# A change to a kernel

A Trainium2 kernel in Tile for eight cores. Each change is traced through the code before it is run; then its result is given, and at the end why.

## The inputs

From the reference program:

~~~python
kernel_name = 'mk_seq_preln_d1_jaxref_r4_a8d051'
~~~

The reference program's inputs, by name, type and shape, before any split over the cores:

~~~text
L0_attn_x: bfloat16 [4, 2048, 256]
L0_attn_ln_g: bfloat16 [256]
L0_attn_ln_b: bfloat16 [256]
L0_attn_h1_w1: bfloat16 [256, 1024]
L0_attn_h1_b1: bfloat16 [1024]
L0_attn_h1_w2: bfloat16 [1024, 256]
L0_attn_h1_b2: bfloat16 [256]
L0_attn_h2_w1: bfloat16 [256, 1024]
L0_attn_h2_b1: bfloat16 [1024]
L0_attn_h2_w2: bfloat16 [1024, 256]
L0_attn_h2_b2: bfloat16 [256]
L0_attn_fm_w1: bfloat16 [256, 1024]
L0_attn_fm_b1: bfloat16 [1024]
L0_attn_fm_w2: bfloat16 [1024, 256]
L0_attn_fm_b2: bfloat16 [256]
L0_ffn_routing_W: bfloat16 [8, 256]
L0_ffn_expert_bias: bfloat16 [8]
L0_ffn_sW1: bfloat16 [256, 128]
L0_ffn_sb1: bfloat16 [128]
L0_ffn_sW2: bfloat16 [128, 256]
L0_ffn_sb2: bfloat16 [256]
L0_ffn_rW1: bfloat16 [8, 256, 128]
L0_ffn_rb1: bfloat16 [8, 128]
L0_ffn_rW2: bfloat16 [8, 128, 256]
L0_ffn_rb2: bfloat16 [8, 256]
~~~

## The kernel

This version passes the check below.

~~~python
import numpy as np
import concourse.tile as tile
from concourse import bass, mybir
from concourse.libnrt import PhysicalAddress, get_dma_mask_from_physical, logical_to_physical_core_id
F32 = mybir.dt.float32
BF16 = mybir.dt.bfloat16
ACTF = mybir.ActivationFunctionType
ALU = mybir.AluOpType
ENG = mybir.EngineType
GROUPS = [list(range(8))]
EPS = 1e-5
NODE = 128
PHYS = [[logical_to_physical_core_id(lg, par, trn_type="TRN2") for lg in range(NODE)] for par in range(2)]
LOGICAL = [{ph: lg for lg, ph in enumerate(m)} for m in PHYS]
def input_shard_spec():
    return {"L0_attn_x": (("core_a", "core_b"), "hbm", None)}
def point_to_point(tc, cc, sem, dst_of, src, target_of, ranks_of):
    for arm in tc.SwitchCoreId([ENG.Pool], n=4 * NODE):
        par = arm.node_id_4 & 1
        lg = LOGICAL[par][arm.pa.phys]
        rank = lg % 8
        phys = lambda r: PHYS[par][lg - rank + r]
        t = target_of(rank)
        if t is not None:
            pa = PhysicalAddress.from_phys(phys(t))
            cc.remote_dma(dst_of(rank), src, remote_sem=sem, pid=pa.pnc, routing_id=arm.pa.rid,
                          dma_engine_mask=get_dma_mask_from_physical(phys(rank), phys(t)))
        else:
            cc.wait_entry_barrier(synchronizes=[src])
        senders = ranks_of(rank)
        if senders:
            inc = sum(bin(get_dma_mask_from_physical(phys(s), phys(rank))).count("1") for s in senders)
            cc.wait_inc(sem, inc, acquire=[dst_of(s) for s in senders])
def kernel(tc, ins, outs):
    nc = tc.nc
    x_d = ins["L0_attn_x"].rearrange("a t d -> (a t) d")
    out_d = outs[0].rearrange("b s d -> (b s) d")
    D, DI, T, NT, C, NC = 256, 1024, 1024, 8, 512, 2
    TPC = C // 128
    g = lambda k: ins["L0_" + k][:]
    with (
        tc.sbuf_pool(name="const", bufs=1) as cp,
        tc.sbuf_pool(name="work", bufs=2) as wp,
        tc.psum_pool(name="psum", bufs=1) as pp,
        tc.manual_schedule(engines={ENG.PE, ENG.Activation}),
    ):
        x_sb = cp.tile([128, NT, D], BF16, name="x_sb")
        def load_x(lo, hi, eng=None):
            (eng or nc.sync).dma_start(out=x_sb[:, lo:hi, :],
                                       in_=x_d[128 * lo : 128 * hi, :].rearrange("(j p) d -> p j d", p=128))
        load_x(0, 2)
        load_x(2, 4)
        load_x(4, 8)
        rows_a = cp.tile([12, 128], BF16, name="rows_a")
        def load_row(eng, r, k, n):
            eng.dma_start(out=rows_a[r : r + n, :], in_=g(k).rearrange("(n p) -> n p", p=128))
        nc.scalar.preload_act_table_set("gelu_and_others")
        load_row(nc.scalar, 0, "attn_ln_g", 2)
        load_row(nc.scalar, 2, "attn_ln_b", 2)
        load_row(nc.gpsimd, 4, "attn_h2_b1", 8)
        def follow(inst, behind):
            tc.add_manual_dep(inst.ins, behind.ins.name, mybir.DependencyInfo(mybir.DependencyClass.NoSync, mybir.DependencyReason.DATA))
            return inst
        w1, w2 = {}, {}
        def load_w1(nm):
            w1[nm] = cp.tile([128, 2, DI], BF16, name=f"w1_{nm}")
            nc.sync.dma_start(out=w1[nm][:], in_=g(f"attn_{nm}_w1").rearrange("(k p) n -> p k n", p=128))
        def load_w2(nm):
            w2[nm] = cp.tile([128, 8, D], BF16, name=f"w2_{nm}")
            nc.sync.dma_start(out=w2[nm][:], in_=g(f"attn_{nm}_w2").rearrange("(k p) n -> p k n", p=128))
        warm = cp.tile([128, C], BF16, name="warm")
        nc.vector.memset(warm[:], 0.0)
        ident = cp.tile([128, 128], BF16, name="ident")
        nc.gpsimd.memset(ident[:], 1.0)
        nc.gpsimd.affine_select(out=ident[:], in_=ident[:], pattern=[[-1, 128]], compare_op=ALU.is_equal,
                                fill=0.0, base=0, channel_multiplier=1)
        mhalf = cp.tile([128, 8], F32, name="mhalf")
        nc.gpsimd.memset(mhalf[:], -0.5)
        def ps_misc(shape, dt, name):
            return pp.tile(shape, dt, name=name, tag="misc", bufs=2)
        def ps_l1(name):
            return pp.tile([128, C], F32, name=name, tag="l1", bufs=4)
        def ps_acc(name):
            return pp.tile([128, 2, D], F32, name=name, tag="acc", bufs=2)
        wps = ps_misc([128, C], F32, "wps")
        ca_ps = ps_misc([128, 12], BF16, "ca_ps")
        for i in range(10):
            nc.tensor.matmul(wps[:], lhsT=warm[:, 0:128], rhs=warm[:], start=True, stop=True)
            if i == 7:
                nc.tensor.transpose(ca_ps[:], rows_a[:], ident[0:12, 0:12])
        ca = cp.tile([128, 12], F32, name="ca")
        load_w1("h2")
        def bcast(nm, vec):
            t = cp.tile([128, D], BF16, name=nm)
            nc.sync.dma_start(out=t[:], in_=vec.unsqueeze(0).to_broadcast([128, D]))
            return t
        load_w2("h2")
        g_bc = bcast("g_bc", g("attn_ln_g"))
        b_bc = bcast("b_bc", g("attn_ln_b"))
        h2b2_bc = bcast("h2b2_bc", g("attn_h2_b2"))
        NB = 28
        rows = cp.tile([NB, 128], BF16, name="rows")
        ofs = {}
        r = 0
        for k, n in (("attn_h1_b1", 8), ("attn_h1_b2", 2), ("attn_fm_b1", 8), ("ffn_sb1", 1), ("ffn_rb1", 8)):
            v = g(k)
            if len(v.shape) == 1:
                v = v.rearrange("(n p) -> n p", p=128)
            nc.sync.dma_start(out=rows[r : r + n, :], in_=v)
            ofs[k] = r
            r += n
        NB_USED = r
        rw_rows = cp.tile([8, D], BF16, name="rw_rows")
        nc.sync.dma_start(out=rw_rows[:], in_=g("ffn_routing_W"))
        load_w1("h1")
        load_w2("h1")
        fmb2_bc = bcast("fmb2_bc", g("attn_fm_b2"))
        pid = nc.sync.partition_id()
        load_w1("fm")
        load_w2("fm")
        ew1 = cp.tile([128, 2, 9, 128], BF16, name="ew1")
        for k in range(2):
            nc.sync.dma_start(out=ew1[:, k, 0:8, :], in_=g("ffn_rW1")[:, 128 * k : 128 * k + 128, :].rearrange("e p h -> p e h"))
        nc.sync.dma_start(out=ew1[:, :, 8, :], in_=g("ffn_sW1").rearrange("(k p) h -> p k h", p=128))
        ew2 = cp.tile([128, 9, D], BF16, name="ew2")
        nc.sync.dma_start(out=ew2[:, 0:8, :], in_=g("ffn_rW2").rearrange("e p d -> p e d"))
        nc.sync.dma_start(out=ew2[:, 8, :], in_=g("ffn_sW2"))
        eb2 = cp.tile([128, D], BF16, name="eb2")
        dmask = cp.tile([128, 128], BF16, name="dmask")
        ebias = cp.tile([128, 8], BF16, name="ebias")
        nc.sync.dma_start(out=ebias[:], in_=g("ffn_expert_bias").unsqueeze(0).to_broadcast([128, 8]))
        cf_pad = [cp.tile([128, TPC, 128], BF16, name=f"cf_pad{c}") for c in range(NC)]
        S_in = cp.tile([128, 2 * D], BF16, name="S_in")
        PIECES = [(j, 1) for j in range(NT)]
        every = [cp.tile([128, 7, n * D], BF16, name=f"every{j}") for j, n in PIECES]
        def clear_buffers(behind):
            follow(nc.vector.memset(S_in[:], 0.0), behind)
            for t in cf_pad:
                follow(nc.vector.memset(t[:], 0.0), behind)
                nc.vector.memset(t[:, :, 8:9], 1.0)
        def late_constants(behind):
            follow(nc.gpsimd.memset(dmask[:], 1.0), behind)
            nc.gpsimd.affine_select(out=dmask[:], in_=dmask[:], pattern=[[1, 128]], compare_op=ALU.is_ge,
                                    fill=0.0, base=0, channel_multiplier=-1)
            follow(nc.gpsimd.memset(eb2[:], 0.0), behind)
            nc.sync.dma_start(out=eb2[0:8, :], in_=g("ffn_rb2"))
            nc.sync.dma_start(out=eb2[8:9, :], in_=g("ffn_sb2").unsqueeze(0))
        def mean_var(src, name):
            n = len(src)
            mv = wp.tile([128, n, 2], F32, name="mv_" + name)
            sts = []
            for s in src:
                sts.append(wp.tile([128, 6], F32, name="st_" + name, bufs=4))
                nc.vector.bn_stats(out=sts[-1][:], in_=s)
            for j in range(n):
                nc.vector.bn_aggr(out=mv[:, j, :], in_=sts[j][:])
            return mv
        def stats(src, name):
            n = len(src)
            mv = mean_var(src, name)
            rs = wp.tile([128, n], F32, name="rs_" + name)
            nc.vector.tensor_scalar(out=rs[:], in0=mv[:, :, 1], scalar1=EPS, scalar2=None, op0=ALU.add)
            pows.append(nc.gpsimd.tensor_tensor(out=rs[:], in0=rs[:], in1=mhalf[:, 0:n], op=ALU.pow))
            return mv, rs
        def norm(out, src, mean, rstd, eng=None):
            (eng or nc.vector).tensor_scalar(out=out, in0=src, scalar1=mean, scalar2=rstd, op0=ALU.subtract, op1=ALU.mult)
        evacs = []
        pows = []
        def transpose_cols(dst, src_tiles, lo, affine=False, on_act=()):
            w = 128 * len(src_tiles)
            for k in range(2):
                tp = ps_misc([128, C], BF16, "tp")
                for j, s in enumerate(src_tiles):
                    nc.tensor.transpose(tp[:, 128 * j : 128 * j + 128], s[:, 128 * k : 128 * k + 128], ident[:])
                o = dst[:, k, lo : lo + w]
                if k in on_act:
                    if affine:
                        nc.scalar.activation(out=o, in_=tp[:, 0:w], func=ACTF.Identity, scale=ca[:, k : k + 1], bias=ca[:, 2 + k : 3 + k])
                    else:
                        nc.scalar.copy(out=o, in_=tp[:, 0:w])
                elif affine:
                    evacs.append(nc.vector.tensor_scalar(out=o, in0=tp[:, 0:w], scalar1=ca[:, k : k + 1], scalar2=ca[:, 2 + k : 3 + k],
                                                         op0=ALU.mult, op1=ALU.add))
                else:
                    nc.vector.tensor_copy(out=o, in_=tp[:, 0:w])
        def keep_warm(n):
            ps = ps_l1("l1_w")
            for _ in range(n):
                nc.tensor.matmul(ps[:], lhsT=warm[:, 0:128], rhs=warm[:], start=True, stop=True)
        cols = cp.tile([128, NB], F32, name="cols")
        def col(k, i):
            if k == "attn_h2_b1":
                return ca[:, 4 + i : 5 + i]
            return cols[:, ofs[k] + i : ofs[k] + i + 1]
        def mlp_l1(nm, rhsT, c, h=None, lo=0, hi=C, hooks={}, ms=range(8)):
            if h is None:
                h = wp.tile([128, 9, C], BF16, name="h", bufs=3)
            for m in ms:
                ps = ps_l1("l1")
                for k in range(2):
                    nc.tensor.matmul(ps[:, lo:hi], lhsT=w1[nm][:, k, 128 * m : 128 * m + 128], rhs=rhsT[:, k, c * C + lo : c * C + hi],
                                     start=(k == 0), stop=(k == 1))
                nc.scalar.activation(out=h[:, m, lo:hi], in_=ps[:, lo:hi], func=ACTF.Gelu, bias=col(f"attn_{nm}_b1", m))
                if m in hooks:
                    hooks[m]()
            return h
        def l2_pair(h, wt, jj, evac, ks=range(8), pre=None, between=None):
            ps = ps_acc("acc")
            for q in range(2):
                i = 2 * jj + q
                first = True
                if pre is not None:
                    pre(ps[:, q, :], i)
                    first = False
                for k in ks:
                    nc.tensor.matmul(ps[:, q, :], lhsT=h[:, k, 128 * i : 128 * i + 128], rhs=wt[:, k, :], start=first, stop=(k == ks[-1]))
                    first = False
                if q == 0 and between is not None:
                    between()
            evac(jj, ps)
        def l2_quad(h, wt, evac, ks=range(8), hooks={}):
            pss = [ps_acc("accq") for _ in range(2)]
            for k in ks:
                for i in range(TPC):
                    nc.tensor.matmul(pss[i // 2][:, i % 2, :], lhsT=h[:, k, 128 * i : 128 * i + 128], rhs=wt[:, k, :],
                                     start=(k == ks[0] and i % 2 == 0), stop=(k == ks[-1]), skip_group_check=True)
                if k in hooks:
                    hooks[k]()
            for jj in range(2):
                evac(jj, pss[jj])
        xh = cp.tile([128, NT, D], BF16, name="xh")
        n_tok = cp.tile([128, NT, D], BF16, name="n_tok")
        nT = cp.tile([128, 2, T], BF16, name="nT")
        xhb = cp.tile([128, NT, D], BF16, name="xhb")
        base = cp.tile([128, NT, D], BF16, name="base")
        mvx = cp.tile([128, NT, 2], F32, name="mvx")
        zs = {}
        rsx = {}
        def first_stats(lo, hi):
            n = hi - lo
            sts = []
            for j in range(lo, hi):
                sts.append(wp.tile([128, 6], F32, name="st_x", bufs=4))
                nc.vector.bn_stats(out=sts[-1][:], in_=x_sb[:, j, :])
            for j in range(lo, hi):
                nc.vector.bn_aggr(out=mvx[:, j, :], in_=sts[j - lo][:])
            rs = wp.tile([128, n], F32, name=f"rs_first{lo}", bufs=1)
            nc.vector.tensor_scalar(out=rs[:], in0=mvx[:, lo:hi, 1], scalar1=1.0 + EPS, scalar2=EPS * EPS, op0=ALU.mult, op1=ALU.add)
            rsx[lo] = rs
            return nc.gpsimd.tensor_tensor(out=rs[:], in0=rs[:], in1=mhalf[:, 0:n], op=ALU.pow)
        def first_norm(lo, hi):
            for i, j in enumerate(range(lo, hi)):
                z = wp.tile([128, D], BF16, name="z", bufs=8)
                norm(z[:], x_sb[:, j, :], mvx[:, j, 0:1], rsx[lo][:, i : i + 1])
                zs[j] = z
        def first_T(lo, hi):
            transpose_cols(nT, [zs[j] for j in range(lo, hi)], 128 * lo, True, on_act=(1,))
        def n_tokens(behind):
            for j in range(NT):
                follow(nc.gpsimd.tensor_tensor(out=n_tok[:, j, :], in0=zs[j][:], in1=g_bc[:], op=ALU.mult), behind)
                nc.gpsimd.tensor_tensor(out=n_tok[:, j, :], in0=n_tok[:, j, :], in1=b_bc[:], op=ALU.add)
        rs_xh = cp.tile([128, NT], F32, name="rs_xh")
        def xh_pow():
            nc.vector.tensor_scalar(out=rs_xh[:], in0=mvx[:, :, 1], scalar1=EPS, scalar2=None, op0=ALU.add)
            nc.gpsimd.tensor_tensor(out=rs_xh[:], in0=rs_xh[:], in1=mhalf[:, 0:NT], op=ALU.pow)
        def xh_norm():
            for j in range(NT):
                norm(xh[:, j, :], x_sb[:, j, :], mvx[:, j, 0:1], rs_xh[:, j : j + 1])
        def residuals():
            for j in range(NT):
                nc.gpsimd.tensor_tensor(out=xhb[:, j, :], in0=xh[:, j, :], in1=b_bc[:], op=ALU.add)
            for j in range(NT):
                nc.gpsimd.tensor_tensor(out=base[:, j, :], in0=x_sb[:, j, :], in1=xh[:, j, :], op=ALU.add)
                nc.gpsimd.tensor_tensor(out=base[:, j, :], in0=base[:, j, :], in1=fmb2_bc[:], op=ALU.add)
        W2t = cp.tile([128, NT, D], BF16, name="W2t", tag="W2t_out")
        W2T = cp.tile([128, 2, T], BF16, name="W2T")
        W1T = cp.tile([128, 2, T], BF16, name="W1T")
        w2_done = []
        def w2_evac(c):
            def f(jj, ps):
                j = TPC * c + 2 * jj
                w2_done.append(nc.vector.tensor_tensor(out=W2t[:, j : j + 2, :], in0=ps[:], in1=h2b2_bc[:].unsqueeze(1).to_broadcast([128, 2, D]), op=ALU.add))
            return f
        P = [cp.tile([128, 2, D], F32, name=f"P{i}") for i in range(3)]
        S_tot = cp.tile([128, 2 * D], BF16, name="S_tot")
        def state(u):
            ps = ps_acc("acc_s")
            for k in range(2):
                for i in range(2):
                    j = 2 * u + i
                    nc.tensor.matmul(ps[:, k, :], lhsT=W2t[:, j, 128 * k : 128 * k + 128], rhs=n_tok[:, j, :],
                                     start=(i == 0), stop=(i == 1))
            if u == 0:
                nc.vector.tensor_copy(out=P[0][:], in_=ps[:])
            elif u < 3:
                nc.vector.tensor_tensor(out=P[u][:], in0=ps[:], in1=P[u - 1][:], op=ALU.add)
            else:
                nc.vector.tensor_tensor(out=S_tot[:].rearrange("p (a b) -> p a b", a=2), in0=ps[:], in1=P[2][:], op=ALU.add)
        def w1_l2(h, c):
            pss = [ps_acc("acc_w1")[:].rearrange("p a b -> p (a b)") for _ in range(2)]
            def mm(m, k):
                nc.tensor.matmul(pss[m], lhsT=w2["h1"][:, k, 128 * m : 128 * m + 128], rhs=h[:, k, 0:C], start=(k == 0), stop=(k == 7))
            def evac(m):
                o = W1T[:, m, c * C : (c + 1) * C]
                nc.scalar.activation(out=o, in_=pss[m], func=ACTF.Identity, bias=col("attn_h1_b2", m))
            for m, ks in ((0, range(0, 6)), (1, range(0, 4)), (0, range(6, 8)), (1, range(4, 8))):
                for k in ks:
                    mm(m, k)
            evac(0)
            evac(1)
        gt = cp.tile([128, NT, D], BF16, name="gt")
        uT = cp.tile([128, 2, T], BF16, name="uT")
        Sp = [cp.tile([128, 2, D], BF16, name=f"Sp{i}") for i in range(4)]
        def attn_scores(c):
            W3 = {}
            pss = [ps_l1("l1_w3") for _ in range(2)]
            for k in range(2):
                for u in range(2):
                    for i in range(2):
                        j, w = TPC * c + 2 * u + i, 256 - 128 * i
                        nc.tensor.matmul(pss[u][:, 256 * i : 256 * i + w], lhsT=W2T[:, k, 128 * j : 128 * j + 128], rhs=W1T[:, k, 128 * j : 128 * j + w],
                                         start=(k == 0 and i == 0), stop=(k == 1), skip_group_check=True)
            for u in range(2):
                t = wp.tile([128, 3, 128], BF16, name="W3s", bufs=4)
                p3 = pss[u][:, 0:384].rearrange("p (a b) -> p a b", a=3)
                nc.vector.tensor_tensor(out=t[:, 0::2, :], in0=p3[:, 0::2, :], in1=dmask[:].unsqueeze(1).to_broadcast([128, 2, 128]), op=ALU.mult)
                nc.scalar.copy(out=t[:, 1, :], in_=p3[:, 1, :])
                W3[u] = t
            return W3
        def attn_out(c, W3):
            for jj in range(TPC // 2):
                ps = ps_acc("acc_t")
                j = TPC * c + 2 * jj
                for q in range(2):
                    for k in range(2):
                        nc.tensor.matmul(ps[:, q, :], lhsT=W1T[:, k, 128 * (j + q) : 128 * (j + q) + 128], rhs=Sp[2 * c + jj][:, k, :],
                                         start=(q == 0 and k == 0), stop=False, skip_group_check=True)
                for q in range(2):
                    for s in range(q + 1):
                        m = 2 if s == 1 else q
                        nc.tensor.matmul(ps[:, q, :], lhsT=W3[jj][:, m, :], rhs=n_tok[:, j + s, :], start=False, stop=(s == q), skip_group_check=True)
                nc.scalar.activation(out=gt[:, TPC * c + 2 * jj : TPC * c + 2 * jj + 2, :], in_=ps[:], func=ACTF.Gelu)
        us = {}
        def chain1(c, jj):
            j = TPC * c + 2 * jj
            mv, rs = stats([gt[:, j + i, :] for i in range(2)], "t")
            x1 = wp.tile([128, 2, D], BF16, name="x1", bufs=4)
            yield
            for i in range(2):
                norm(x1[:, i, :], gt[:, j + i, :], mv[:, i, 0:1], rs[:, i : i + 1])
            nc.vector.tensor_tensor(out=x1[:], in0=x1[:], in1=g_bc[:].unsqueeze(1).to_broadcast([128, 2, D]), op=ALU.mult)
            yield
            nc.vector.tensor_tensor(out=x1[:], in0=x1[:], in1=xhb[:, j : j + 2, :], op=ALU.add)
            mv, rs = stats([x1[:, i, :] for i in range(2)], "x1")
            yield
            for i in range(2):
                u = wp.tile([128, D], BF16, name="u", bufs=8)
                norm(u[:], x1[:, i, :], mv[:, i, 0:1], rs[:, i : i + 1])
                us[j + i] = u
            yield
        x2 = cp.tile([128, NT, D], BF16, name="x2")
        xnT = cp.tile([128, 2, T], BF16, name="xnT")
        xs = {}
        def x2_evac(c, behind=None):
            def f(jj, ps):
                j = TPC * c + 2 * jj
                t = nc.vector.tensor_tensor(out=x2[:, j : j + 2, :], in0=ps[:], in1=base[:, j : j + 2, :], op=ALU.add)
                if behind is not None:
                    follow(t, behind)
            return f
        def chain2(c, jj):
            j = TPC * c + 2 * jj
            mv, rs = stats([x2[:, j + i, :] for i in range(2)], "x2")
            yield
            for i in range(2):
                t = wp.tile([128, D], BF16, name="xn", bufs=8)
                norm(t[:], x2[:, j + i, :], mv[:, i, 0:1], rs[:, i : i + 1])
                xs[j + i] = t
            yield
        rwT = cp.tile([128, 2, 8], BF16, name="rwT")
        def router(c):
            lp = ps_misc([128, TPC, 8], F32, "lp")
            for i in range(TPC):
                j = TPC * c + i
                for k in range(2):
                    nc.tensor.matmul(lp[:, i, :], lhsT=xnT[:, k, 128 * j : 128 * j + 128], rhs=rwT[:, k, :], start=(k == 0), stop=(k == 1))
            yield
            lg = wp.tile([128, TPC, 8], F32, name="lg")
            nc.vector.tensor_tensor(out=lg[:], in0=lp[:], in1=ebias[:].unsqueeze(1).to_broadcast([128, TPC, 8]), op=ALU.add)
            sp = wp.tile([128, TPC, 8], F32, name="sp")
            nc.vector.tensor_scalar(out=sp[:], in0=lg[:], scalar1=20.0, scalar2=None, op0=ALU.min)
            nc.scalar.activation(out=sp[:], in_=sp[:], func=ACTF.Exp)
            nc.scalar.activation(out=sp[:], in_=sp[:], func=ACTF.Ln, bias=1.0)
            yield
            nc.vector.scalar_tensor_tensor(out=sp[:], in0=sp[:], scalar=2.0 ** -64, in1=lg[:], op0=ALU.max, op1=ALU.max)
            nc.scalar.activation(out=sp[:], in_=sp[:], func=ACTF.Ln)
            act = wp.tile([128, TPC, 8], F32, name="act")
            nc.scalar.activation(out=act[:], in_=sp[:], func=ACTF.Exp, scale=0.5)
            yield
            m8 = wp.tile([128, TPC, 8], F32, name="m8")
            rep = wp.tile([128, TPC, 8], F32, name="rep")
            for i in range(TPC):
                nc.vector.max(out=m8[:, i, :], in_=lg[:, i, :])
            nc.vector.memset(m8[:, :, 2:8], -3.0e38)
            yield
            for i in range(TPC):
                nc.vector.match_replace(out=rep[:, i, :], in_to_replace=m8[:, i, :], in_values=lg[:, i, :], imm_value=-3.2e38)
            nc.vector.tensor_tensor(out=rep[:], in0=rep[:], in1=lg[:], op=ALU.not_equal)
            yield
            cfp = cf_pad[c][:].rearrange("p i (q e) -> p i q e", q=4)[:, :, :, 0:8]
            nc.vector.tensor_tensor(out=cfp, in0=act[:].unsqueeze(2).to_broadcast([128, TPC, 4, 8]),
                                    in1=rep[:].unsqueeze(2).to_broadcast([128, TPC, 4, 8]), op=ALU.mult)
            yield
        def router_T(c):
            cp_ps = ps_misc([128, C], BF16, "cp_ps")
            for i in range(TPC):
                nc.tensor.transpose(cp_ps[:, 128 * i : 128 * i + 128], cf_pad[c][:, i, :], ident[:])
            cfT = wp.tile([128, C], BF16, name="cfT")
            nc.vector.tensor_copy(out=cfT[:], in_=cp_ps[:])
            return cfT
        EXPERTS = [8] + list(range(8))
        def moe_l1(c, e, silus, lo=0, hi=C):
            ps = ps_l1("l1_e")
            w = hi - lo
            for k in range(2):
                nc.tensor.matmul(ps[:, 0:w], lhsT=ew1[:, k, e, :], rhs=xnT[:, k, c * C + lo : c * C + hi], start=(k == 0), stop=(k == 1))
            b = col("ffn_sb1", 0) if e == 8 else col("ffn_rb1", e)
            nc.scalar.activation(out=silus[:, e, :], in_=ps[:, 0:w], func=ACTF.Silu, bias=b)
        bcs = {}
        def spread(cfT, half, *es):
            for e in es:
                bc = wp.tile([128, C // 2], BF16, name="bc", bufs=12)
                nc.vector.stream_shuffle(out=bc[:].bitcast(F32), in_=cfT[:, C // 2 * half : C // 2 * half + C // 2].bitcast(F32), mask=[e] * 32)
                bcs[e] = bc
        def weigh(h, *es, eng=None):
            for e in es:
                (eng or nc.vector).tensor_tensor(out=h[:, e, :], in0=h[:, e, :], in1=bcs[e][:], op=ALU.mult)
        out_sb = cp.tile([128, NT, D], BF16, name="out_sb", tag="W2t_out")
        out_v = out_d.rearrange("(r j p) d -> p r j d", r=8, p=128)
        def gather(cc, piece):
            j, n = PIECES[piece]
            point_to_point(tc, cc, cc.sems[1 + piece], lambda r: every[piece][:, r - 1, :],
                           out_sb[:, j : j + n, :].rearrange("p a b -> p (a b)"),
                           lambda r: 0 if r else None, lambda r: range(1, 8) if r == 0 else ())
            with tc.If(pid == 0):
                for q in range(n):
                    nc.sync.dma_start(out=out_v[:, 0, j + q, :], in_=out_sb[:, j + q, :])
                    nc.sync.dma_start(out=out_v[:, 1:8, j + q, :], in_=every[piece][:, :, q * D : (q + 1) * D])
        def moe_out(j, n, ps):
            nc.vector.tensor_tensor(out=out_sb[:, j : j + n, :], in0=ps, in1=x2[:, j : j + n, :], op=ALU.add)
        with tc.manual_schedule(engines={ENG.DVE, ENG.Pool}):
            first_stats(0, 2)
            first_stats(2, 4)
            first_norm(0, 2)
            nc.vector.tensor_copy(out=ca[:], in_=ca_ps[:])
            first_norm(2, 4)
            first_T(0, 4)
            first_stats(4, 6)
            last_pow = first_stats(6, 8)
            first_norm(4, 6)
            first_norm(6, 8)
            xh_pow()
            h2 = [mlp_l1("h2", nT, 0, hooks={6: lambda: first_T(4, 8)})]
            xh_norm()
        n_tokens(last_pow)
        clear_buffers(evacs[-1])
        late_constants(last_pow)
        h2.append(mlp_l1("h2", nT, 1))
        cols_ps = ps_misc([128, NB], BF16, "cols_ps")
        nc.tensor.transpose(cols_ps[:, 0:NB_USED], rows[0:NB_USED, :], ident[0:NB_USED, 0:NB_USED])
        nc.vector.tensor_copy(out=cols[:, 0:NB_USED], in_=cols_ps[:, 0:NB_USED])
        rwT_ps = ps_misc([128, 2, 8], BF16, "rwT_ps")
        for k in range(2):
            nc.tensor.transpose(rwT_ps[:, k, :], rw_rows[:, 128 * k : 128 * k + 128], ident[0:8, 0:8])
        nc.vector.tensor_copy(out=rwT[:], in_=rwT_ps[:])
        for jj in range(2):
            l2_pair(h2[0], w2["h2"], jj, w2_evac(0))
        h1 = [mlp_l1("h1", nT, 0)]
        for jj in range(2):
            l2_pair(h2[1], w2["h2"], jj, w2_evac(1))
        W2T_half = lambda lo: transpose_cols(W2T, [W2t[:, j, :] for j in range(lo, lo + 2)], 128 * lo, on_act=(0, 1))
        for u in range(4):
            state(u)
            if u < 3:
                W2T_half(2 * u)
        with tc.collective(replica_groups=GROUPS, shared_outs=[S_in[:]] + [e[:] for e in every], sems=1 + len(PIECES)) as cc:
            point_to_point(tc, cc, cc.sems[0], lambda r: S_in[:], S_tot[:],
                           lambda r: r + 1 if r % 2 == 0 else None, lambda r: (r - 1,) if r % 2 else ())
            w1_l2(h1[0], 0)
            W2T_half(6)
            residuals()
            W3a = attn_scores(0)
            nc.vector.tensor_copy(out=Sp[0][:].rearrange("p a b -> p (a b)"), in_=S_in[:])
            for u in range(3):
                nc.vector.tensor_tensor(out=Sp[u + 1][:], in0=S_in[:].rearrange("p (a b) -> p a b", a=2), in1=P[u][:], op=ALU.add)
            attn_out(0, W3a)
            h1.append(mlp_l1("h1", nT, 1))
            w1_l2(h1[1], 1)
            for jj in range(2):
                for _ in chain1(0, jj):
                    pass
            uT_of = lambda j: transpose_cols(uT, [us[j + i] for i in range(2)], 128 * j, True, on_act=(1,))
            uT_of(0)
            W3b = attn_scores(1)
            uT_of(2)
            attn_out(1, W3b)
            xnT_of = lambda c, on_act: transpose_cols(xnT, [xs[j] for j in range(TPC * c, TPC * c + TPC)], C * c, on_act=on_act)
            with tc.manual_schedule(engines={ENG.DVE, ENG.Pool}):
                hf = [mlp_l1("fm", uT, 0)]
                c0, c1 = chain1(1, 0), chain1(1, 1)
                for step in (c0, c1, c0, c0, c1, c0, c1):
                    next(step)
                def first_half():
                    uT_of(4)
                    next(c1)
                pa = []
                l2_quad(hf[0], w2["fm"], lambda jj, ps: pa.append(ps), hooks={3: first_half})
                H = C // 2
                hb = wp.tile([128, 9, C], BF16, name="h", bufs=3)
                fm_b = lambda half, ms: mlp_l1("fm", uT, 1, h=hb, lo=H * half, hi=H * half + H, ms=ms)
                x0, x1 = chain2(0, 0), chain2(0, 1)
                x2_evac(0)(0, pa[0])
                next(x0)
                fm_b(0, range(4))
                uT_of(6)
                fm_b(0, range(4, 8))
                x2_evac(0)(1, pa[1])
                next(x1)
                next(x0)
                next(x1)
                fm_b(1, range(4))
                ps = ps_acc("acc")
                def fm_l2(i, ks):
                    for k in ks:
                        nc.tensor.matmul(ps[:, i, :], lhsT=hb[:, k, 128 * i : 128 * i + 128], rhs=w2["fm"][:, k, :], start=(k == 0 and i == 0), stop=(k == 7), skip_group_check=True)
                fm_l2(0, range(4))
                fm_b(1, (4, 5))
                fm_l2(0, range(4, 8))
                fm_b(1, (6, 7))
                nc.scalar.preload_act_table_set("natural_log_exp_and_others")
                xnT_of(0, ())
                fm_l2(1, range(8))
                ra = router(0)
                next(ra)
                next(ra)
                x2_evac(1)(0, ps)
                next(ra)
                y0, y1 = chain2(1, 0), chain2(1, 1)
                next(y0)
                next(ra)
                next(ra)
                l2_pair(hb, w2["fm"], 1, x2_evac(1))
                next(ra)
                next(y0)
                hA = wp.tile([128, 9, C], BF16, name="h", bufs=3)
                hB = [wp.tile([128, 9, H], BF16, name="h_half", bufs=2) for _ in range(2)]
                hA_half = [hA[:, :, H * u : H * u + H] for u in range(2)]
                cfT = [None, None]
                for e in EXPERTS[0:4]:
                    moe_l1(0, e, hA)
                next(y1)
                cfT[0] = router_T(0)
                for e in EXPERTS[4:9]:
                    moe_l1(0, e, hA)
                spread(cfT[0], 0, 0, 1, 2)
                weigh(hA_half[0], 1, eng=nc.gpsimd)
                next(y1)
                weigh(hA_half[0], 0, 2)
                spread(cfT[0], 0, 3, 4)
                weigh(hA_half[0], 3, eng=nc.gpsimd)
                xnT_of(1, ())
                weigh(hA_half[0], 4)
                nc.scalar.preload_act_table_set("natural_log_exp_and_others")
                def moe_bias(c, ps, i, start):
                    nc.tensor.matmul(ps, lhsT=cfT[c][:, 128 * i : 128 * i + 128], rhs=eb2[:], start=start, stop=False, skip_group_check=True)
                def moe_mm(ps, jj, es):
                    for e in es:
                        for q in range(2):
                            i = 2 * jj + q
                            nc.tensor.matmul(ps[:, q, :], lhsT=hA[:, e, 128 * i : 128 * i + 128], rhs=ew2[:, e, :],
                                             start=(e == 8 and q == 0), stop=(e == 7), skip_group_check=True)
                        if e == 8:
                            for q in range(2):
                                moe_bias(0, ps[:, q, :], 2 * jj + q, False)
                def moe_pair_out(ps, jj):
                    for q in range(2):
                        moe_out(2 * jj + q, 1, ps[:, q : q + 1, :])
                        gather(cc, 2 * jj + q)
                pm = ps_acc("acc_m")
                moe_mm(pm, 0, (8,))
                rb = router(1)
                next(rb)
                next(rb)
                spread(cfT[0], 0, 5, 6, 7)
                weigh(hA_half[0], 6, 7)
                weigh(hA_half[0], 5, eng=nc.gpsimd)
                moe_mm(pm, 0, range(0, 8))
                lo_l1 = lambda n0, n1: [moe_l1(1, e, hB[0], 0, H) for e in EXPERTS[n0:n1]]
                next(rb)
                next(rb)
                next(rb)
                next(rb)
                moe_pair_out(pm, 0)
                lo_l1(0, 4)
                cfT[1] = router_T(1)
                spread(cfT[0], 1, 0, 1, 2, 3)
                weigh(hA_half[1], 0, 2)
                weigh(hA_half[1], 1, 3, eng=nc.gpsimd)
                spread(cfT[0], 1, 4, 5, 6, 7)
                weigh(hA_half[1], 4, 6, 7)
                weigh(hA_half[1], 5, eng=nc.gpsimd)
                pm = ps_acc("acc_m")
                moe_mm(pm, 1, (8, 0))
                lo_l1(4, 6)
                moe_mm(pm, 1, (1, 2, 3))
                lo_l1(6, 8)
                moe_mm(pm, 1, (4, 5, 6, 7))
                lo_l1(8, 9)
                spread(cfT[1], 0, 0, 1, 2, 3)
                weigh(hB[0], 1, eng=nc.gpsimd)
                weigh(hB[0], 0, 2)
                moe_pair_out(pm, 1)
                weigh(hB[0], 3)
                spread(cfT[1], 0, 4, 5, 6, 7)
                weigh(hB[0], 4, 5, 6, 7)
                def out_tile(i):
                    ps = ps_acc("acc_f")
                    moe_bias(1, ps[:, 0, :], i, True)
                    for e in EXPERTS:
                        nc.tensor.matmul(ps[:, 0, :], lhsT=hB[i // 2][:, e, 128 * (i % 2) : 128 * (i % 2) + 128], rhs=ew2[:, e, :], start=False, stop=(e == EXPERTS[-1]), skip_group_check=True)
                    moe_out(TPC + i, 1, ps[:, 0:1, :])
                    gather(cc, TPC + i)
                hi_l1 = lambda n0, n1: [moe_l1(1, e, hB[1], H, C) for e in EXPERTS[n0:n1]]
                hi_l1(0, 4)
                spread(cfT[1], 1, 0, 1, 2, 3)
                weigh(hB[1], 0, 1)
                out_tile(0)
                hi_l1(4, 9)
                weigh(hB[1], 2)
                spread(cfT[1], 1, 4, 5, 6, 7)
                weigh(hB[1], 3, 4, 5, 6, 7)
                for i in range(1, TPC):
                    out_tile(i)
~~~

## The check

Each version is built for the chip and then run in the instruction-level simulator with its race detector on. The run must end, and the outputs must be finite and agree with the reference within bounds. A version can fail by a data race, a semaphore race, a deadlock, NaN or inf, wrong values, a read of memory that it has not written, or a refusal by the build. The simulator fills memory that was never written with NaN and refuses most reads of bytes that still belong to an earlier tile. Tile gives a tile its slot at its first write; tiles of one tag take their slots in the order in which the code first writes them, while other ready work may be reordered; a deadlock over slots is found when the kernel is built.

## Change 1, to the kernel above

~~~diff
--- before.py
+++ after.py
@@ -411,12 +411,12 @@
             nc.vector.tensor_tensor(out=cfp, in0=act[:].unsqueeze(2).to_broadcast([128, TPC, 4, 8]),
                                     in1=rep[:].unsqueeze(2).to_broadcast([128, TPC, 4, 8]), op=ALU.mult)
             yield
-        def router_T(c):
+        def router_T(c, on_act=False):
             cp_ps = ps_misc([128, C], BF16, "cp_ps")
             for i in range(TPC):
                 nc.tensor.transpose(cp_ps[:, 128 * i : 128 * i + 128], cf_pad[c][:, i, :], ident[:])
             cfT = wp.tile([128, C], BF16, name="cfT")
-            nc.vector.tensor_copy(out=cfT[:], in_=cp_ps[:])
+            (nc.scalar.copy if on_act else nc.vector.tensor_copy)(out=cfT[:], in_=cp_ps[:])
             return cfT
         EXPERTS = [8] + list(range(8))
         def moe_l1(c, e, silus, lo=0, hi=C):
@@ -591,38 +591,38 @@
                 rb = router(1)
                 next(rb)
                 next(rb)
-                spread(cfT[0], 0, 5, 6, 7)
+                spread(cfT[0], 0, 5, 6)
+                weigh(hA_half[0], 5, eng=nc.gpsimd)
+                next(rb)
+                spread(cfT[0], 0, 7)
                 weigh(hA_half[0], 6, 7)
-                weigh(hA_half[0], 5, eng=nc.gpsimd)
                 moe_mm(pm, 0, range(0, 8))
+                moe_pair_out(pm, 0)
                 lo_l1 = lambda n0, n1: [moe_l1(1, e, hB[0], 0, H) for e in EXPERTS[n0:n1]]
+                lo_l1(0, 4)
+                spread(cfT[0], 1, 0, 1, 2, 3)
+                weigh(hA_half[1], 1, 3, eng=nc.gpsimd)
+                weigh(hA_half[1], 0, 2)
+                spread(cfT[0], 1, 4, 5, 6, 7)
+                weigh(hA_half[1], 5, eng=nc.gpsimd)
+                weigh(hA_half[1], 4, 6, 7)
                 next(rb)
                 next(rb)
                 next(rb)
-                next(rb)
-                moe_pair_out(pm, 0)
-                lo_l1(0, 4)
-                cfT[1] = router_T(1)
-                spread(cfT[0], 1, 0, 1, 2, 3)
-                weigh(hA_half[1], 0, 2)
-                weigh(hA_half[1], 1, 3, eng=nc.gpsimd)
-                spread(cfT[0], 1, 4, 5, 6, 7)
-                weigh(hA_half[1], 4, 6, 7)
-                weigh(hA_half[1], 5, eng=nc.gpsimd)
                 pm = ps_acc("acc_m")
-                moe_mm(pm, 1, (8, 0))
+                moe_mm(pm, 1, (8,))
                 lo_l1(4, 6)
-                moe_mm(pm, 1, (1, 2, 3))
-                lo_l1(6, 8)
-                moe_mm(pm, 1, (4, 5, 6, 7))
-                lo_l1(8, 9)
+                moe_mm(pm, 1, (0, 1, 2))
+                lo_l1(6, 9)
+                moe_mm(pm, 1, (3, 4, 5, 6, 7))
+                cfT[1] = router_T(1, on_act=True)
+                moe_pair_out(pm, 1)
                 spread(cfT[1], 0, 0, 1, 2, 3)
-                weigh(hB[0], 1, eng=nc.gpsimd)
+                weigh(hB[0], 1, 3, eng=nc.gpsimd)
                 weigh(hB[0], 0, 2)
-                moe_pair_out(pm, 1)
-                weigh(hB[0], 3)
                 spread(cfT[1], 0, 4, 5, 6, 7)
-                weigh(hB[0], 4, 5, 6, 7)
+                weigh(hB[0], 5, eng=nc.gpsimd)
+                weigh(hB[0], 4, 6, 7)
                 def out_tile(i):
                     ps = ps_acc("acc_f")
                     moe_bias(1, ps[:, 0, :], i, True)
@@ -633,11 +633,11 @@
                 hi_l1 = lambda n0, n1: [moe_l1(1, e, hB[1], H, C) for e in EXPERTS[n0:n1]]
                 hi_l1(0, 4)
                 spread(cfT[1], 1, 0, 1, 2, 3)
-                weigh(hB[1], 0, 1)
+                weigh(hB[1], 1, 3, eng=nc.gpsimd)
+                weigh(hB[1], 0, 2)
                 out_tile(0)
                 hi_l1(4, 9)
-                weigh(hB[1], 2)
                 spread(cfT[1], 1, 4, 5, 6, 7)
-                weigh(hB[1], 3, 4, 5, 6, 7)
+                weigh(hB[1], 4, 5, 6, 7)
                 for i in range(1, TPC):
                     out_tile(i)
~~~

### Trace

1. The diff, hunk by hunk.
 - `router_T` gains `on_act`. The copy of `cp_ps` (tag "misc", 2 bufs, PSUM) into `cfT` may run on ScalarE.
 - In the first-chunk tail, `spread(cfT[0], 0, 5, 6, 7)` is split, one `next(rb)` moves ahead of `moe_mm(pm, 0, range(0, 8))`, and `moe_pair_out(pm, 0)` and `lo_l1(0, 4)` come earlier. The `hA_half[1]` weighing precedes the last three `next(rb)`. The `moe_mm(pm, 1, ...)` groups become (8,), (0,1,2), (3..7), with `lo_l1` calls (4,6) and (6,9).
 - `cfT[1] = router_T(1, on_act=True)` moves after the last `moe_mm`, and `moe_pair_out(pm, 1)` moves ahead of the first `spread(cfT[1], ...)`. In `hB[0]`, experts 1, 3 and 5 are weighed on Pool.
 - In the last hunk, `hB[1]` experts 1 and 3 are weighed on Pool and 0 and 2 on DVE, all before `out_tile(0)` and `hi_l1(4, 9)`. After that only 4 to 7 are weighed.

2. Is the ScalarE copy legal? `cp_ps` is PSUM BF16 [128, 512], 1 KiB per partition in one bank, and `cfT` is SBUF BF16. The Trainium skill's PSUM page lets ScalarE read PSUM at any dtype, and the 4-byte restriction concerns writes only. The ScalarE page says copy appears in every set. The operands are legal.

3. Does the router generator still run to its end before `router_T(1)`? It has six `yield`s. The old calls were two, then four. The new ones are two, one, then three, again six. The sixth segment writes `cfp` into `cf_pad[1]`, and `router_T(1)` comes after `moe_mm(pm, 1, (3, 4, 5, 6, 7))`, behind it in code order. The transposes therefore depend on the DVE write already traced. Segment 3 uses `sp` and `lg` from segment 2, still in order. This closes.

4. Does the split spread leave any `bcs[e]` stale on `hA_half[0]`? Experts 0 to 4 were weighed earlier. Now 5 and 6 are spread, 5 is weighed on Pool, 7 is spread, and 6 and 7 are weighed. All eight are weighed once before `moe_mm(pm, 0, range(0, 8))`. For half 1, 0..3 are spread, then 1, 3 and 0, 2 are weighed. Then 4..7 are spread, and 5 and 4, 6, 7 are weighed. Each `bcs[e]` is the half-1 tile at the time of use. `hA` was filled by `EXPERTS[0:4]` and `EXPERTS[4:9]`, all nine planes, before any of this.

5. Could the `bc` slots (12 bufs) deadlock? Numbering from the first `spread(cfT[0], 0, 0, 1, 2)`: half 0 uses 0 to 7, half 1 uses 8 to 15, `hB[0]` uses 16 to 23, `hB[1]` uses 24 to 31. Number 12 (half-1 expert 4) finds a slot once 0 is free; its reader is `weigh(hA_half[0], 0, 2)`, earlier on DVE. Number 15 finds one once 0 to 3 are free, and 3 is read by the earlier Pool `weigh(hA_half[0], 3, ...)`. Number 19 finds one once 0 to 7 are free, all weighed before `moe_mm(pm, 0, ...)`. Number 27 finds one once 0 to 15 are free, the last of them (half-1 expert 7) also weighed earlier. Each reader precedes the new write in code, and the operands of the Pool readers come only from earlier DVE and ScalarE work. No cycle is formed here.

6. Can the four manual queues block one another around `router_T(1)`? DVE runs `moe_out` for tiles 2 and 3 and then the shuffle that waits on the ScalarE copy. That copy follows `lo_l1(6, 9)` on ScalarE and waits on PE transposes behind `moe_mm(pm, 1, ...)`. The PE group waits on the weighing of `hA_half[1]`, issued on DVE and Pool before the three `next(rb)`. Nothing on that chain waits on the later DVE shuffle, so the order is acyclic.

7. PSUM accumulation in the second pair: `start=(e == 8 and q == 0)` fires in `moe_mm(pm, 1, (8,))`, and `stop` at e == 7 in the last group. The groups cover 8, 0..7 once. The intervening `lo_l1` matmuls use tag "l1", whose tiles are separate from the "acc" tile, so their clears do not reach `pm`'s bank.

8. `hB[0]`: are planes written before being weighed? `EXPERTS = [8] + list(range(8))`, so `lo_l1(0, 4)` writes 8, 0, 1, 2; `lo_l1(4, 6)` writes 3, 4; `lo_l1(6, 9)` writes 5, 6, 7. Weighing starts after all three. Experts 1, 3, 0, 2, 5, 4, 6, 7 are each weighed once.

9. `hB[1]`: the same question. `hi_l1(0, 4)` takes `EXPERTS[0:4]`, the planes 8, 0, 1, 2. Next comes `spread(cfT[1], 1, 0, 1, 2, 3)` and the new `weigh(hB[1], 1, 3, eng=nc.gpsimd)`. For e = 3 this issues `tensor_tensor(out=h[:, 3, :], in0=h[:, 3, :], in1=bcs[3][:], op=ALU.mult)`. Who has written `hB[1][:, 3, :]`? The only writer is `moe_l1(1, 3, hB[1], H, C)`, the first call in `hi_l1(4, 9)` since `EXPERTS[4:9]` is 3, 4, 5, 6, 7. That call comes after the weigh and after `out_tile(0)`.

10. Could an older tile's data be there, or some other line order the read behind the Silu? Tag "h_half" has `bufs=2` and exactly two tiles, `hB[0]` and `hB[1]`, so the second slot has had no earlier writer under that tag. Dependencies follow code order, so the Silu is placed after the Pool multiply (write after write), never before it. The Pool instruction reads 256 BF16 elements per partition that nothing wrote, NaN in the simulator.

11. What follows it? The Silu of expert 3 then overwrites the plane, and the only weighing left is `weigh(hB[1], 4, 5, 6, 7)`. Expert 3 would enter `out_tile(2)` and `out_tile(3)` unscaled by its router coefficient, so finite but wrong values would come later. The old code weighed 3 after `hi_l1(4, 9)`, and that order is the one lost.

12. Forecast: the legality, slot, queue and accumulation checks close. The early weigh of expert 3 in `hB[1]` is certain on every schedule, since code order fixes it. The read of unwritten bytes is met first, NaN as its direct product is the next nearest label, and the unscaled expert in the last two tiles ranks behind.

Verdict before the run: it reads memory that it has not written, or goes out of bounds (chance of passing: 3 in 100).

### Result

The version read memory that it had not written, or went out of bounds.

~~~text
concourse.bass_interp.WorkerFailure: Worker process crashed during simulation: 1 (exit code 1), 2 (exit code 1), 3 (exit code 1), 4 (exit code 1), 5 (exit code 1), 6 (exit code 1), 7 (exit code 1), 8 (exit code 1)
Worker 1 raised RuntimeError: Attempt to read data for sbuf tensor h_half_1912 (id: 164) accessed memory that's uninitialized
(The other workers' errors are in this exception's `raised`, and on stderr.)
~~~

## Trying a fix

Step 9 found this fault. Worker 1's h_half_1912 (id 164) carries the name shared by hB[0] and hB[1]; step 8 clears hB[0]. Expert 3 of hB[1] has to be weighed between its Silu in hi_l1(4, 9) and out_tile(2), and can stay on Pool.

~~~diff
--- before.py
+++ after.py
@@ -634,8 +634,9 @@
                 hi_l1(0, 4)
                 spread(cfT[1], 1, 0, 1, 2, 3)
-                weigh(hB[1], 1, 3, eng=nc.gpsimd)
+                weigh(hB[1], 1, eng=nc.gpsimd)
                 weigh(hB[1], 0, 2)
                 out_tile(0)
                 hi_l1(4, 9)
+                weigh(hB[1], 3, eng=nc.gpsimd)
                 spread(cfT[1], 1, 4, 5, 6, 7)
                 weigh(hB[1], 4, 5, 6, 7)
~~~

Plane 3 is now written by its Silu, scaled once on Pool, then read by tiles 2 and 3. Its bc tile, number 27, is held longer, but numbers end at 31 and those last four find slots once 0 to 19 are free, of which 16 to 19 are read by the hB[0] weighing. Pool reaches the multiply behind the gather of out_tile(0), which needs no plane of hB[1]. A second fault hidden in the reordered tail is the remaining risk, and a small one. Chance of passing: 90 in 100.

The patched version passed the check.

The pass confirms that weighing expert 3 after its Silu removes the read, and that no second fault stops the run in the simulator; the patched version was not run on a chip. It cures the fault. The early Pool multiply of expert 3, ahead of `out_tile(0)`, is given up. By the code, another place was the split of the fills: `hi_l1(0, 5)` before the weighing and `hi_l1(5, 9)` after `out_tile(0)`; that order was not run.

## Why change 1 failed

An in-place multiply reads its output plane, and Tile takes dependencies from code order. A writer that stands later is therefore placed behind the multiply and cannot supply its input. Before the change only experts 0 and 1 of `hB[1]` were weighed early, both filled by `hi_l1(0, 4)`, and the rest came after `hi_l1(4, 9)`.

A chip would be harmed as well: the Silu overwrites the early product, and plane 3 is not weighed again. Expert 3 would therefore reach `out_tile(2)` and `out_tile(3)` without its router coefficient, by the code (not run).

The trace in hindsight. The forecast was right. Step 9 decided it by expanding `EXPERTS[0:4]` and `EXPERTS[4:9]`. Step 10 then excluded an older tile by counting two `h_half` slots.

Recounted: six `yield`s against two, one and three `next(rb)`; 32 `bc` tiles over 12 slots; nine planes in `hB[0]`, and eight weighed once each. All agree with the code.

The second consequence, step 11's unscaled expert 3, is absent from the patched version, which weighs 3 after its Silu. That version also keeps the moved `router_T(1, on_act=True)`, the split spreads and the reordered queues, so its pass agrees with steps 2 to 8 for the build and the simulator.

To carry over. When an in-place operation over a list of planes moves ahead of part of the loop that fills them, expand the index list (here `EXPERTS` starts with 8) and check that every plane named is written before that point.
